# Two-layer relational graph network with neighbour sums, self products and layer normalisation

A Trainium2 kernel in raw Bass, and a series of changes to it. Each change is traced through the code, then its result is given.

Edges are handled in groups of eight 128-edge chunks: Pool gathers source rows by indirect DMA into eight `rows` slots, PE multiplies them with one-hot destination windows of 16 nodes, and DVE adds each window into `acc`. In the first layer PE also forms per-edge basis weights, ACT copies the sums to `zsb` and `project` applies the bases; the second layer sums plain rows. When `in_order` holds, each layer runs in one pass and finished quads of four node tiles are normalised and stored while later groups still run; otherwise the Else path sweeps the windows repeatedly. After a first copy from `tps[0]`, index columns go from `src_t` to the eight slots of `idx` on ACT, counted by `idx_ready`. Semaphores order the engines: `gathered` per slot, `z_done`, `z_copied`, `y_done` and `group_added` per group, and the `n1`/`n2` counters per quad.

## The inputs

The reference program's inputs, by name, type and shape:

~~~text
x: float32 [12500, 128]
src: int32 [212500]
dst: int32 [212500]
edge_type_16: int32 [212500]
L0_gnn_weight: float32 [8, 128, 128]
L0_gnn_w_comp: float32 [16, 8]
L0_gnn_h_bias: float32 [128]
L1_gnn_W_neigh: float32 [128, 128]
L1_gnn_W_self: float32 [128, 128]
L1_gnn_b_self: float32 [128]
~~~

## The kernel

This version passes the check below. Parts that the changes do not touch are left out, as marked.

~~~python
import concourse.bass as bass
from concourse import mybir
from contextlib import ExitStack
F32 = mybir.dt.float32
I32 = mybir.dt.int32
ALU = mybir.AluOpType
ACT = mybir.ActivationFunctionType
AX = mybir.AxisListType.X
DVE_ONLY = [mybir.EngineType.DVE]
P = 128
WIN = 16
CPG = 8
UNROLL = 8
SLOTS = 8
AHEAD = 4
TPH = 4
QUAD = TPH * P
LAST = 3
LAG = 3
FAR = 65536.0
EPS = 1e-5
def gnn_kernel(nc, x_in, src, dst, etype, weight, w_comp, h_bias, w_neigh, w_self, b_self, x1_rows, out):
    n_nodes, d = x_in.shape
    (n_edges,) = src.shape
    n_bases = weight.shape[0]
    n_rels = w_comp.shape[0]
    assert d == P and n_rels * CPG == P and weight.shape[1] == d and weight.shape[2] == d
    group_edges = CPG * P
    full_chunks = n_edges // P
    rest_edges = n_edges - full_chunks * P
    etiles = -(-n_edges // (P * P))
    chunks = etiles * P
    groups = chunks // CPG
    bodies = groups // UNROLL
    last_tile_chunks = full_chunks - (etiles - 1) * P
    assert 0 < last_tile_chunks < P and rest_edges > 0 and groups % UNROLL == 0
    last_group = groups - 1
    last_group_chunks = full_chunks - last_group * CPG
    assert 0 < last_group_chunks < CPG
    ntiles = -(-n_nodes // P)
    full_ntiles = n_nodes // P
    rest_nodes = n_nodes - full_ntiles * P
    tiles_p = -(-ntiles // UNROLL) * UNROLL
    nodes_p = tiles_p * P
# ... lines 45 to 47 left out
    HALF = UNROLL // 2
    ctx = ExitStack()
    with ctx:
        def sb(name, shape, dt=F32):
            return ctx.enter_context(nc.sbuf_tensor(name, shape, dt))
        def pb(name, shape):
            return ctx.enter_context(nc.psum_tensor(name, shape, F32))
        def sem(name):
            return ctx.enter_context(nc.semaphore(name))
# ... lines 57 to 188 left out
        with nc.Block() as block:
# ... lines 190 to 210 left out
            def _(pool):
                nc.gpsimd.iota(lane_i[:, :], pattern=[[1, WIN]], base=0, channel_multiplier=0).then_inc(s_const, 1)
                nc.gpsimd.iota(part_i[:, :], pattern=[[0, 1]], base=0, channel_multiplier=1).then_inc(s_const, 1)
                nc.gpsimd.iota(due_i[:, :], pattern=[[2 * QUAD, etiles]], base=(1 - LAG) * QUAD,
                               channel_multiplier=0).then_inc(s_const, 1)
                nc.gpsimd.memset(ident[:, :], 0.0).then_inc(s_pl, 1)
                pool.wait_ge(s_pl, 1)
                nc.gpsimd.affine_select(out=ident[:, :], in_=ident[:, :], compare_op=ALU.not_equal, fill=1.0, base=0,
                                        pattern=[[-1, P]], channel_multiplier=1).then_inc(s_const, 1)
                nc.gpsimd.memset(wc_blk[:, :, :], 0.0).then_inc(s_blk0, 1)
                nc.gpsimd.memset(src_t[:, chunks:chunks + SLOTS * CPG], 0).then_inc(s_const, 1)
                pool.wait_ge(w1.idx_ready, 1)
                for s in range(AHEAD):
                    for c in range(CPG):
                        pool.indirect_dma_start(
                            out=rows[:, s, c, :], out_offset=None, in_=x_in,
                            in_offset=bass.IndirectOffsetOnAxis(ap=idx[:, s, c:c + 1], axis=0)).then_inc(first_in[s], 16)
            @block.scalar
            def _(act):
                act.wait_ge(s_first, 16)
                nc.scalar.copy(work3, src_i[:, 0, :]).then_inc(s_firstf, 1)
                act.wait_ge(s_firstt, 1)
                nc.scalar.copy(idx[:, :, :].rearrange("p s c -> p (s c)"), tps[0][:, 0, 0:SLOTS * CPG]).then_inc(w1.idx_ready, SLOTS)
                act.wait_ge(s_ids, 96)
                nc.scalar.copy(work0, src_i).then_inc(s_srcf, 1)
                act.wait_ge(s_bias, 16)
                part = nodes_p // len(quads)
                for k, (q, m) in enumerate(quads):
                    act.wait_ge(s_tr, k + 1)
                    nc.scalar.copy(src_t[:, q * P:(q + m) * P], tps[0][:, 0:m, :]).then_inc(s_trc, 1)
                    nc.scalar.copy(acc[:, 0, k * part:(k + 1) * part], bias_col[:, 0:1].to_broadcast([P, part])).then_inc(s_set, 1)
                act.wait_ge(s_dl, 1)
                nc.scalar.activation(std[:, 0:1], onesm[:, 0:1], ACT.Sqrt).then_inc(s_al, 1)
                act.wait_ge(s_al, 1)
                act.wait_ge(s_set, len(quads))
            @block.vector
            def _(dve):
# ... lines 248 to 253 left out
                nc.vector.tensor_copy(lane[:, :], lane_i[:, :])
                nc.vector.tensor_scalar(rel_of_p_i[:, :], part_i[:, :], n_rels - 1, None, ALU.bitwise_and).then_inc(s_dl, 1)
                nc.vector.tensor_copy(due[:, :], due_i[:, :]).then_inc(s_dl, 1)
                nc.vector.tensor_copy(late[:, 0:1], part_i[:, :]).then_inc(s_dl, 1)
# ... lines 258 to 260 left out
                dve.wait_ge(s_dl, 4)
                nc.vector.tensor_scalar(due[:, :], due[:, :], late[:, 1:2], None, ALU.add).then_inc(s_dl, 1)
                dve.wait_ge(s_dl, 5)
                nc.vector.tensor_scalar(late[:, 1:2], late[:, 0:1], float(P - LAST * CPG), float(last_quad * QUAD),
# ... lines 265 to 272 left out
                dve.wait_ge(s_dl, 9)
                nc.vector.tensor_scalar(lo, lo, float(n_nodes), None, ALU.min).then_inc(s_lo, 1)
                dve.wait_ge(s_lo, 1)
                nc.vector.tensor_tensor(work2, work1, lo.unsqueeze(2).to_broadcast([P, etiles, P]),
# ... lines 277 to 300 left out
                nc.vector.tensor_copy(span[0:1, 0:1], flags[0:1, 0:1]).then_inc(s_dl, 1)
                nc.vector.tensor_scalar(flags[0:1, 2:3], flags[0:1, 0:1], float(WIN), None, ALU.is_lt).then_inc(s_dl, 1)
                dve.wait_ge(s_dl, 18)
                nc.vector.scalar_tensor_tensor(out=span[0:1, 1:2], in0=flags[0:1, 1:2], scalar=0.0,
# ... lines 305 to 309 left out
            def _(pe):
                pe.wait_ge(s_const, 4)
                pe.wait_ge(s_firstf, 1)
                nc.tensor.transpose(tps[0][:, 0, :], work3, ident[:, :]).then_inc(s_firstt, 1)
                pe.wait_ge(w1.idx_ready, SLOTS)
                pe.wait_ge(s_relf, 1)
                pe.wait_ge(s_srcf, 1)
# ... lines 317 to 335 left out
                nc.tensor.matmul(lbank[0][0:1, 0, :], wide, ident[:, :], start=True, stop=True)
                nc.tensor.matmul(lbank[0][0:1, 1, :], late[:, 0:1], ident[:, :], start=True, stop=True).then_inc(s_rowp, 1)
                for k, (q, m) in enumerate(quads):
                    if k:
# ... lines 340 to 343 left out
        nc.all_engine_barrier()
        span_v = nc.values_load(span[0:1, 0:1], min_val=0, max_val=n_nodes - 1,
                                skip_runtime_bounds_check_because="a difference of two node numbers")
        in_order = nc.values_load(span[0:1, 1:2], min_val=0, max_val=1,
                                  skip_runtime_bounds_check_because="a comparison's result")
        def gather_groups(pool, w, table, first=0):
            def body(i, us):
                for u in us:
                    s = u % SLOTS
                    pool.wait_ge(w.idx_ready, i * UNROLL + u + 1)
                    pool.sem_inc(w.turn, 1)
                    real = CPG
                    if isinstance(i, int) and i * UNROLL + u == last_group:
                        real = last_group_chunks + 1
                    for c in range(real):
                        pool.indirect_dma_start(
                            out=rows[:, s, c, :], out_offset=None, in_=table,
                            in_offset=bass.IndirectOffsetOnAxis(ap=idx[:, s, c:c + 1], axis=0)
                        ).then_inc(w.gathered[s], 16 if c < real - 1 else 16 * (CPG - real + 1))
            body(0, range(first, UNROLL))
            with pool.Fori(1, bodies - 1) as i:
                body(i, range(UNROLL))
            body(bodies - 1, range(UNROLL))
        def forget_gathers(pool, w):
            for s in range(SLOTS):
                pool.wait_ge(w.gathered[s], groups // SLOTS * 16 * CPG)
            pool.dma_reset(range(w.gathered[0].num, w.gathered[-1].num + 1))
        def stage_first_indices(w):
            for s in range(SLOTS):
                nc.scalar.copy(idx[:, s, :], src_t[:, s * CPG:(s + 1) * CPG]).then_inc(w.idx_ready, 1)
        def stage_indices(w, i, u):
            nc.scalar.copy(idx[:, u % SLOTS, :],
                           src_t[:, bass.ds((i * UNROLL + u + SLOTS) * CPG, CPG)]).then_inc(w.idx_ready, 1)
        def rows_in(pe, w, i, u):
            pe.wait_ge(w.gathered[u % SLOTS], (i * (UNROLL // SLOTS) + u // SLOTS + 1) * 16 * CPG)
        def make_onehot(i, u):
            r = rel_t[:, bass.ds((i * UNROLL + u) * CPG, CPG)]
            return nc.vector.tensor_tensor(oh1[:, u % 2], r.unsqueeze(2).to_broadcast([P, CPG, WIN]),
                                           lane[:, :].unsqueeze(1).to_broadcast([P, CPG, WIN]), ALU.is_equal)
        def add_group(dve, w, i, u, ready, kinds):
            _, starts = nc.values_load_multi_w_load_instructions(
                base[0:1, bass.ds((i * UNROLL + u) * CPG, CPG)], engines=DVE_ONLY, min_val=0, max_val=n_nodes,
                skip_runtime_bounds_check_because="clamped to the number of nodes, and acc is padded")
            dve.wait_ge(ready, i * UNROLL + u + 1 + 2)
            dve.wait_ge(w.group_added, i * UNROLL + u + 2)
            for c in range(CPG):
                target = acc[:, 0:kinds, bass.ds(starts[c], WIN)]
                if c:
                    dve.wait_ge(w.rmw, i * (UNROLL * (CPG - 1)) + u * (CPG - 1) + c)
                add = nc.vector.tensor_tensor(target, target, yps[u % 2][:, 0:kinds, c, :], ALU.add)
                add.then_inc(w.rmw if c < CPG - 1 else w.group_added, 1)
        def next_sweep(dve, w):
            nc.vector.tensor_scalar(lane[:, :], lane[:, :], float(WIN), None, ALU.add).then_inc(w.moved, 1)
            nc.vector.tensor_scalar(base[0:1, :], base[0:1, :], float(WIN), float(n_nodes), ALU.add,
                                    ALU.min).then_inc(w.moved, 1)
            dve.wait_ge(w.moved, 2)
        def load_relations_by_body(sp, w):
            def relations(i, h, count):
                for q in range(count):
                    g0 = (i * UNROLL + h * HALF + q) * group_edges
                    one = etype[g0:g0 + group_edges] if isinstance(g0, int) else etype[bass.ds(g0, group_edges)]
                    sp.dma_start(erep[:, h, q, :],
                                 one.rearrange("(c e) -> c e", c=CPG).unsqueeze(1).to_broadcast([CPG, n_rels, P])
                                 ).then_inc(w.relations_in[h], 16)
            def last_half():
                e0 = full_chunks * P
                part = last_group_chunks * n_rels
                sp.dma_start(erep[part:part + n_rels, 1, HALF - 1, 0:rest_edges],
                             etype[e0:n_edges].rearrange("(c e) -> c e", c=1).to_broadcast([n_rels, rest_edges])
                             ).then_inc(w.relations_tail, 16)
                sp.wait_ge(w.relations_tail, 16)
                relations(bodies - 1, 1, HALF - 1)
                g0 = last_group * group_edges
                sp.dma_start(erep[0:part, 1, HALF - 1, :],
                             etype[g0:e0].rearrange("(c e) -> c e", e=P).unsqueeze(1)
                             .to_broadcast([last_group_chunks, n_rels, P])).then_inc(w.relations_in[1], 16)
            def load(i):
                first = isinstance(i, int) and i == 0
                last = isinstance(i, int) and i == bodies - 1
                for h in range(2):
                    if not first:
                        sp.wait_ge(w.eoh_ready, i * 2 + h - 1)
                    if last and h:
                        last_half()
                    else:
                        relations(i, h, HALF)
            return load
        def copy_sums(act, w, i, u):
            act.wait_ge(w.y_done, i * UNROLL + u + 1)
            act.wait_ge(w.z_done, i * UNROLL + u + 1 + 2)
            nc.scalar.copy(zsb[:, u % 2], zps[u % 2][:, :, :, :]).then_inc(w.z_copied, 1)
            stage_indices(w, i, u)
        def scale_onehot(dve, w, i, u):
            g = i * UNROLL + u
            h = u // HALF
            if u % HALF == 0:
                dve.wait_ge(w.wc_ready, i * 2 + h + 1)
                dve.wait_ge(w.relations_in[h], (i + 1) * 16 * HALF)
                nc.vector.tensor_scalar(eoh[:, h], erep[:, h], rel_of_p[:, 0:1], None,
                                        ALU.is_equal).then_inc(w.eoh_ready, 1)
            make_onehot(i, u).then_inc(w.onehot, 1)
            dve.wait_ge(w.z_done, g + 1)
            dve.wait_ge(w.wc_ready, i * 2 + h + 1 + 2)
            dve.wait_ge(w.onehot, g + 1)
            nc.vector.tensor_tensor(
                a[:, u % 2], oh1[:, u % 2].unsqueeze(2).to_broadcast([P, CPG, n_bases, WIN]),
                wcp[:, h, u % HALF, :].rearrange("p (c b) -> p c b", c=CPG).unsqueeze(3)
                .to_broadcast([P, CPG, n_bases, WIN]), ALU.mult).then_inc(w.a_ready, 1)
        def basis_sums(pe, w, i, u):
            g = i * UNROLL + u
            h = u // HALF
            if u % HALF == 0:
                pe.wait_ge(w.a_ready, g + 1)
                pe.wait_ge(w.eoh_ready, i * 2 + h + 1)
                for q in range(HALF):
                    last = nc.tensor.matmul(wcp[:, h, q, :], eoh[:, h, q, :],
                                            wc_blk[:, :, :].rearrange("p c b -> p (c b)"), start=True, stop=True)
                last.then_inc(w.wc_ready, 1)
            pe.wait_ge(w.z_copied, g + 1)
            pe.wait_ge(w.a_ready, g + 1 + 1)
            rows_in(pe, w, i, u)
            for c in range(CPG):
                last = nc.tensor.matmul(zps[u % 2][:, c], rows[:, u % SLOTS, c, :], a[:, u % 2, c],
                                        start=True, stop=True)
            last.then_inc(w.z_done, 1)
        def project(pe, w, i, u):
            g = i * UNROLL + u
# ... lines 471 to 475 left out
            last.then_inc(w.y_done, 1)
        def free_slot(act, w, i, u):
            act.wait_ge(w.z_done, i * UNROLL + u + 1 + 2)
            stage_indices(w, i, u)
        def plain_onehot(dve, w, i, u):
            dve.wait_ge(w.z_done, i * UNROLL + u + 1)
            make_onehot(i, u).then_inc(w.a_ready, 1)
        def plain_sums(pe, w, i, u):
# ... lines 484 to 488 left out
            for c in range(CPG):
                last = nc.tensor.matmul(yps[u % 2][:, 0, c], rows[:, u % SLOTS, c, :], oh1[:, u % 2, c],
                                        start=True, stop=True)
            last.then_inc(w.z_done, 1)
        def load_rows(sp, n, k, table):
            sp.wait_ge(n.added, k + 1)
            sp.dma_start(xin[:, 0], table[bass.ds(k * QUAD, QUAD), :].rearrange("(t p) f -> p t f", p=P)
                         ).then_inc(n.loaded, 16)
        def load_late_rows(sp, n, table):
            k = last_quad - 1
            sp.dma_start(xin[:, 1], table[k * QUAD:(k + 1) * QUAD, :].rearrange("(t p) f -> p t f", p=P)
                         ).then_inc(n.loaded_late, 16)
        def load_last_rows(sp, n, table, after):
            sp.wait_ge(n.added, after + 2)
            sp.dma_start(xin[:, 0, 0, :], table[last_quad * QUAD:full_ntiles * P, :]).then_inc(n.loaded, 16)
            sp.dma_start(xin[0:rest_nodes, 0, 1, :], table[full_ntiles * P:n_nodes, :]).then_inc(n.loaded, 16)
        def stage_sums(act, n, k, m=TPH):
            act.wait_ge(n.product, k + 1)
            nc.scalar.copy(stage[:, 0:m], acc[:, 0, bass.ds(k * QUAD, m * P)]).then_inc(n.staged, 1)
        def stage_means(dve, n, k, m=TPH):
            dve.wait_ge(n.product, k + 1)
# ... lines 510 to 517 left out
        def turn_sums(pe, n, k, m=TPH):
            pe.wait_ge(n.added, k + 1)
            pe.wait_ge(n.staged, k + 1)
            for j in range(m):
                last = nc.tensor.transpose(tps[1][:, j, :], stage[:, j, :], ident[:, :])
            last.then_inc(n.product, 1)
        def turn_x1(pe, n, k, loaded, count, s=0, m=TPH):
            pe.wait_ge(n.xt_ready, k + 1)
            pe.wait_ge(loaded, count)
            for j in range(m):
                last = nc.tensor.transpose(tps[0][:, j, :], xin[:, s, j, :], ident[:, :])
            last.then_inc(n.turned, 1)
        def copy_x1t(act, n, k, m=TPH):
            act.wait_ge(n.product, k + 1)
            act.wait_ge(n.turned, k + 1)
            nc.scalar.copy(xt[:, 0:m, :], tps[0][:, 0:m, :]).then_inc(n.xt_ready, 1)
# ... lines 534 to 559 left out
        def roots(act, n, k):
            act.wait_ge(n.stats, k + 1)
            nc.scalar.activation(std[:, :], mv[:, :, 1], ACT.Sqrt, bias=epst[:, 0:1], scale=1.0).then_inc(n.std, 1)
# ... lines 563 to 569 left out
        def normalise(act, n, k, s=0, m=TPH):
            act.wait_ge(n.factors, k + 1)
            act.sem_inc(n.step_a, 1)
            for j in range(m):
                last = nc.scalar.activation(xout[:, s, j, :], xout[:, s, j, :], ACT.Identity, bias=shift[:, j:j + 1],
                                            scale=rstd[:, j:j + 1])
            last.then_inc(n.norm, 1)
        def store_rows(sp, n, k, table):
            sp.wait_ge(n.norm, k + 2)
            sp.dma_start(table[bass.ds(k * QUAD, QUAD), :].rearrange("(t p) f -> p t f", p=P),
                         xout[:, 0]).then_inc(n.stored, 16)
        def store_late_rows(sp, n, table):
            k = last_quad - 1
            sp.wait_ge(n.norm, k + 2)
            sp.dma_start(table[k * QUAD:(k + 1) * QUAD, :].rearrange("(t p) f -> p t f", p=P),
                         xout[:, 1]).then_inc(n.stored_late, 16)
        def store_last_rows(sp, n, table):
            sp.wait_ge(n.norm, last_quad + 2)
            sp.dma_start(table[last_quad * QUAD:full_ntiles * P, :], xout[:, 0, 0, :]).then_inc(n.stored_late, 16)
            sp.dma_start(table[full_ntiles * P:n_nodes, :], xout[0:rest_nodes, 0, 1, :]).then_inc(n.stored_late, 16)
        assert full_ntiles == last_quad * TPH + 1
        w2 = Sweep("_o2")
        n1, n2 = Norm("_o1"), Norm("_o2")
        with nc.If(in_order):
            degrees_zero = sem("degrees_zero")
            last_tiles = ntiles - last_quad * TPH
            late_quad = last_quad - 1
            assert bodies - LAG == late_quad
            with nc.Block() as block:
                @block.sync
                def _(sp):
                    load = load_relations_by_body(sp, w1)
                    for i in range(LAG + 1):
                        load(i)
                    load_rows(sp, n1, 0, x_in)
                    load_late_rows(sp, n1, x_in)
                    with sp.Fori(LAG + 1, bodies - 1) as i:
                        load(i)
                        load_rows(sp, n1, i - LAG, x_in)
                        store_rows(sp, n1, i - LAG - 1, x1_rows)
                    load(bodies - 1)
                    load_rows(sp, n1, late_quad - 1, x_in)
                    store_rows(sp, n1, late_quad - 2, x1_rows)
                    load_last_rows(sp, n1, x_in, late_quad - 1)
                    store_rows(sp, n1, late_quad - 1, x1_rows)
                    store_late_rows(sp, n1, x1_rows)
                    store_last_rows(sp, n1, x1_rows)
                    sp.wait_ge(n1.stored, (late_quad + 1) * 16)
                    sp.wait_ge(n1.stored_late, 48)
                    load_rows(sp, n2, 0, x1_rows)
                    load_late_rows(sp, n2, x1_rows)
                    with sp.Fori(0, late_quad - 1) as k:
                        load_rows(sp, n2, k + 1, x1_rows)
                        store_rows(sp, n2, k, out)
                    load_last_rows(sp, n2, x1_rows, late_quad - 1)
                    store_rows(sp, n2, late_quad - 1, out)
                    store_late_rows(sp, n2, out)
                    store_last_rows(sp, n2, out)
                    sp.wait_ge(n2.stored, (late_quad + 1) * 16)
                    sp.wait_ge(n2.stored_late, 48)
                @block.gpsimd
                def _(pool):
                    gather_groups(pool, w1, x_in, first=AHEAD)
                    pool.wait_ge(n1.stored, (late_quad + 1) * 16)
                    pool.wait_ge(n1.stored_late, 48)
                    pool.sem_inc(w1.turn, 1)
                    gather_groups(pool, w2, x1_rows[0:n_nodes, :])
                @block.scalar
                def _(act):
                    act.sem_inc(w1.z_copied, 2)
                    act.sem_inc(n1.norm, 1)
                    def layer1(i, quads_too, end=False):
                        k = i - LAG
                        for u in range(UNROLL):
                            if u == UNROLL - LAST + 1 and end:
                                roots(act, n1, late_quad)
                            copy_sums(act, w1, i, u)
                            if u == UNROLL - LAST + 1 and end:
                                normalise(act, n1, late_quad, 1)
                            if not quads_too:
                                continue
                            if u == 0:
                                act.wait_ge(w1.group_added, i * UNROLL + 2)
                                stage_sums(act, n1, k)
                            if u == 3:
                                roots(act, n1, k)
                            if u == 5:
                                normalise(act, n1, k)
                            if u == UNROLL - LAST and end:
                                act.wait_ge(w1.group_added, groups - LAST + 2)
                                stage_sums(act, n1, late_quad)
                    with act.Fori(0, LAG) as i:
                        layer1(i, False)
                    with act.Fori(LAG, bodies - 1) as i:
                        layer1(i, True)
                    layer1(bodies - 1, True, end=True)
                    act.wait_ge(w1.idx_ready, groups + SLOTS)
                    stage_first_indices(w2)
                    act.wait_ge(w1.group_added, groups + 2)
                    stage_sums(act, n1, last_quad, last_tiles)
                    roots(act, n1, last_quad)
                    normalise(act, n1, last_quad, 0, last_tiles)
                    act.sem_inc(n2.xt_ready, 1)
                    act.sem_inc(n2.norm, 1)
                    act.wait_ge(n1.norm, last_quad + 2)
                    act.sem_inc(n1.start, 1)
                    def layer2(i, quads_too, end=False):
                        k = i - LAG
                        for u in range(UNROLL):
                            if u == 1 and quads_too:
                                copy_x1t(act, n2, k)
                            if u == 5 and quads_too:
                                roots(act, n2, k)
                            if u == 6 and quads_too:
                                normalise(act, n2, k)
                            free_slot(act, w2, i, u)
                            if u == UNROLL - LAST and end:
                                copy_x1t(act, n2, late_quad)
                            if u == UNROLL - 1 and end:
                                roots(act, n2, late_quad)
                    with act.Fori(0, LAG) as i:
                        layer2(i, False)
                    with act.Fori(LAG, bodies - 1) as i:
                        layer2(i, True)
                    layer2(bodies - 1, True, end=True)
                    normalise(act, n2, late_quad, 1)
                    copy_x1t(act, n2, last_quad, last_tiles)
                    roots(act, n2, last_quad)
                    normalise(act, n2, last_quad, 0, last_tiles)
                @block.vector
                def _(dve):
                    dve.sem_inc(w1.a_ready, 1)
                    dve.sem_inc(w1.group_added, 2)
                    dve.sem_inc(n1.added, 1)
                    dve.sem_inc(n1.stored, 16)
                    def zero_quad(k):
                        nc.vector.tensor_copy(acc[:, 0, bass.ds(k * QUAD, QUAD)],
                                              zero[:, 0:1].to_broadcast([P, QUAD])).then_inc(n1.zeroed, 1)
                    def layer1(i, quads_too, end=False):
                        k = i - LAG
                        for u in range(UNROLL):
                            scale_onehot(dve, w1, i, u)
                            if u == UNROLL - LAST + 2 and end:
                                tile_factors(dve, n1, late_quad)
                            if u:
                                add_group(dve, w1, i, u - 1, w1.y_done, 1)
                            if u == 2 and quads_too:
                                free_rows_out(dve, n1, k)
# ... lines 718 to 743 left out
                    dve.sem_inc(n2.stored, 16)
                    def layer2(i, quads_too, end=False):
                        k = i - LAG
                        for u in range(UNROLL):
# ... lines 748 to 758 left out
                            if u == UNROLL - LAST and end:
                                dve.wait_ge(w2.group_added, groups - LAST + 2)
                                stage_means(dve, n2, late_quad)
                            if u == UNROLL - 1 and end:
                                add_rows(dve, n2, late_quad, n2.loaded_late, 16, 1)
                                tile_stats(dve, n2, late_quad, 1)
                        add_group(dve, w2, i, UNROLL - 1, w2.z_done, 2)
                    with dve.Fori(0, LAG) as i:
                        layer2(i, False)
                    with dve.Fori(LAG, bodies - 1) as i:
                        layer2(i, True)
                    layer2(bodies - 1, True, end=True)
                    tile_factors(dve, n2, late_quad)
                    dve.wait_ge(w2.group_added, groups + 2)
                    stage_means(dve, n2, last_quad, last_tiles)
                    dve.wait_ge(n2.stored, (late_quad + 1) * 16)
                    add_rows(dve, n2, last_quad, n2.loaded, (late_quad + 2) * 16, 0, last_tiles)
                    tile_stats(dve, n2, last_quad, 0, last_tiles)
                    tile_factors(dve, n2, last_quad)
                @block.tensor
                def _(pe):
                    pe.sem_inc(w1.wc_ready, 2)
                    pe.sem_inc(w1.z_done, 2)
                    pe.sem_inc(w1.y_done, 2)
                    pe.sem_inc(n1.product, 1)
                    def layer1(i, quads_too, end=False):
                        for u in range(UNROLL):
                            basis_sums(pe, w1, i, u)
                            project(pe, w1, i, u)
                            if u == 1 and quads_too:
                                turn_sums(pe, n1, i - LAG)
                            if u == UNROLL - LAST and end:
                                turn_sums(pe, n1, late_quad)
                    with pe.Fori(0, LAG) as i:
                        layer1(i, False)
                    with pe.Fori(LAG, bodies - 1) as i:
                        layer1(i, True)
                    layer1(bodies - 1, True, end=True)
                    turn_sums(pe, n1, last_quad, last_tiles)
                    pe.wait_ge(n1.added, last_quad + 2)
                    pe.sem_inc(w2.z_done, 2)
                    pe.sem_inc(n2.product, 1)
                    def layer2(i, quads_too, end=False):
                        k = i - LAG
                        for u in range(UNROLL):
                            plain_sums(pe, w2, i, u)
                            if u == 0 and quads_too:
                                turn_x1(pe, n2, k, n2.loaded, (k + 1) * 16)
                            if u == 3 and quads_too:
                                both_products(pe, n2, k)
                            if u == UNROLL - LAST and end:
                                turn_x1(pe, n2, late_quad, n2.loaded_late, 16, 1)
                            if u == UNROLL - LAST + 1 and end:
                                both_products(pe, n2, late_quad)
                    with pe.Fori(0, LAG) as i:
                        layer2(i, False)
                    with pe.Fori(LAG, bodies - 1) as i:
                        layer2(i, True)
                    layer2(bodies - 1, True, end=True)
                    turn_x1(pe, n2, last_quad, n2.loaded, (late_quad + 2) * 16, 0, last_tiles)
                    both_products(pe, n2, last_quad, last_tiles)
        with nc.Else():
            w, n = w2, n1
            base_kept = sem("base_kept")
            last_tiles = ntiles - last_quad * TPH
            with nc.Block() as block:
                @block.gpsimd
                def _(pool):
                    for s in range(AHEAD):
                        pool.wait_ge(first_in[s], 16 * CPG)
                @block.vector
                def _(dve):
                    nc.vector.tensor_copy(base0[0:1, :], base[0:1, :]).then_inc(base_kept, 1)
                    dve.wait_ge(base_kept, 1)
            nc.all_engine_barrier()
            with nc.Fori(0, span_v + 1, WIN):
                with nc.Block() as block:
                    @block.sync
                    def _(sp):
                        load = load_relations_by_body(sp, w)
                        load(0)
                        with sp.Fori(1, bodies - 1) as i:
                            load(i)
                        load(bodies - 1)
                    @block.gpsimd
                    def _(pool):
                        gather_groups(pool, w, x_in)
                        forget_gathers(pool, w)
                    @block.scalar
                    def _(act):
                        act.sem_inc(w.z_copied, 2)
                        stage_first_indices(w)
                        with act.Fori(0, bodies) as i:
                            for u in range(UNROLL):
                                copy_sums(act, w, i, u)
                    @block.vector
                    def _(dve):
                        dve.sem_inc(w.a_ready, 1)
                        dve.sem_inc(w.group_added, 2)
                        with dve.Fori(0, bodies) as i:
                            for u in range(UNROLL):
                                scale_onehot(dve, w, i, u)
                                if u:
                                    add_group(dve, w, i, u - 1, w.y_done, 1)
                            add_group(dve, w, i, UNROLL - 1, w.y_done, 1)
                        dve.wait_ge(w.group_added, groups + 2)
                        next_sweep(dve, w)
                    @block.tensor
                    def _(pe):
                        pe.sem_inc(w.wc_ready, 2)
                        pe.sem_inc(w.z_done, 2)
                        pe.sem_inc(w.y_done, 2)
                        with pe.Fori(0, bodies) as i:
                            for u in range(UNROLL):
                                basis_sums(pe, w, i, u)
                                project(pe, w, i, u)
# ... lines 875 to 877 left out
                def _(act):
                    act.sem_inc(n.norm, 1)
                    with act.Fori(0, last_quad) as k:
                        stage_sums(act, n, k)
                        roots(act, n, k)
                        normalise(act, n, k)
                    stage_sums(act, n, last_quad, last_tiles)
                    roots(act, n, last_quad)
                    normalise(act, n, last_quad, 0, last_tiles)
                @block.tensor
                def _(pe):
                    pe.sem_inc(n.product, 1)
                    with pe.Fori(0, last_quad) as k:
                        turn_sums(pe, n, k)
                    turn_sums(pe, n, last_quad, last_tiles)
                @block.vector
                def _(dve):
                    dve.sem_inc(n.added, 1)
                    dve.sem_inc(n.stored, 16)
                    nc.vector.tensor_copy(base[0:1, :], base0[0:1, :]).then_inc(n.start, 1)
                    nc.vector.tensor_copy(lane[:, :], lane_i[:, :])
                    with dve.Fori(0, last_quad) as k:
                        free_rows_out(dve, n, k)
                        add_rows(dve, n, k, n.loaded, (k + 1) * 16)
                        tile_stats(dve, n, k)
                        tile_factors(dve, n, k)
                    dve.wait_ge(n.stored, (last_quad + 1) * 16)
                    add_rows(dve, n, last_quad, n.loaded, (last_quad + 2) * 16, 0, last_tiles)
                    tile_stats(dve, n, last_quad, 0, last_tiles)
                    tile_factors(dve, n, last_quad)
                @block.gpsimd
                def _(pool):
                    pool.wait_ge(n.start, 1)
                    def zero_both(k):
                        pool.wait_ge(n.product, k + 2)
                        pool.sem_inc(n.step_p, 1)
                        nc.gpsimd.tensor_copy(acc[:, :, bass.ds(k * QUAD, QUAD)],
                                              zero[:, 0:1].unsqueeze(2).to_broadcast([P, 2, QUAD]))
                    with pool.Fori(0, last_quad) as k:
                        zero_both(k)
                    zero_both(last_quad)
                @block.sync
                def _(sp):
                    with sp.Fori(0, last_quad) as k:
                        load_rows(sp, n, k, x_in)
                        store_rows(sp, n, k, x1_rows)
                    load_last_rows(sp, n, x_in, last_quad - 1)
                    store_last_rows(sp, n, x1_rows)
                    sp.wait_ge(n.stored, (last_quad + 1) * 16)
                    sp.wait_ge(n.stored_late, 32)
            nc.all_engine_barrier(sems_to_clear=n.all)
            with nc.Fori(0, span_v + 1, WIN):
                with nc.Block() as block:
                    @block.gpsimd
                    def _(pool):
                        gather_groups(pool, w, x1_rows[0:n_nodes, :])
                        forget_gathers(pool, w)
                    @block.scalar
                    def _(act):
                        stage_first_indices(w)
                        with act.Fori(0, bodies) as i:
                            for u in range(UNROLL):
                                free_slot(act, w, i, u)
                    @block.vector
                    def _(dve):
                        dve.sem_inc(w.group_added, 2)
                        with dve.Fori(0, bodies) as i:
                            for u in range(UNROLL):
                                plain_onehot(dve, w, i, u)
                                if u:
                                    add_group(dve, w, i, u - 1, w.z_done, 2)
                            add_group(dve, w, i, UNROLL - 1, w.z_done, 2)
                        dve.wait_ge(w.group_added, groups + 2)
                        next_sweep(dve, w)
                    @block.tensor
                    def _(pe):
                        pe.sem_inc(w.z_done, 2)
                        with pe.Fori(0, bodies) as i:
                            for u in range(UNROLL):
                                plain_sums(pe, w, i, u)
# ... lines 958 to 960 left out
                def _(act):
                    act.sem_inc(n.norm, 1)
                    act.sem_inc(n.xt_ready, 1)
                    with act.Fori(0, last_quad) as k:
                        copy_x1t(act, n, k)
                        roots(act, n, k)
                        normalise(act, n, k)
                    copy_x1t(act, n, last_quad, last_tiles)
                    roots(act, n, last_quad)
                    normalise(act, n, last_quad, 0, last_tiles)
                @block.tensor
                def _(pe):
                    pe.sem_inc(n.product, 1)
                    with pe.Fori(0, last_quad) as k:
                        turn_x1(pe, n, k, n.loaded, (k + 1) * 16)
                        both_products(pe, n, k)
                    turn_x1(pe, n, last_quad, n.loaded, (last_quad + 2) * 16, 0, last_tiles)
                    both_products(pe, n, last_quad, last_tiles)
                @block.vector
                def _(dve):
                    dve.sem_inc(n.added, 1)
                    dve.sem_inc(n.stored, 16)
                    with dve.Fori(0, last_quad) as k:
                        stage_means(dve, n, k)
                        free_rows_out(dve, n, k)
                        add_rows(dve, n, k, n.loaded, (k + 1) * 16)
                        tile_stats(dve, n, k)
                        tile_factors(dve, n, k)
                    stage_means(dve, n, last_quad, last_tiles)
                    dve.wait_ge(n.stored, (last_quad + 1) * 16)
                    add_rows(dve, n, last_quad, n.loaded, (last_quad + 2) * 16, 0, last_tiles)
                    tile_stats(dve, n, last_quad, 0, last_tiles)
                    tile_factors(dve, n, last_quad)
                @block.sync
                def _(sp):
                    with sp.Fori(0, last_quad) as k:
                        load_rows(sp, n, k, x1_rows)
                        store_rows(sp, n, k, out)
                    load_last_rows(sp, n, x1_rows, last_quad - 1)
                    store_last_rows(sp, n, out)
                    sp.wait_ge(n.stored, (last_quad + 1) * 16)
                    sp.wait_ge(n.stored_late, 32)
_INS = ["x", "src", "dst", "edge_type_16", "L0_gnn_weight", "L0_gnn_w_comp", "L0_gnn_h_bias", "L1_gnn_W_neigh",
        "L1_gnn_W_self", "L1_gnn_b_self"]
def kernel(**inputs):
# ... lines 1006 to 1011 left out
    for name in _INS:
        a = _np.ascontiguousarray(inputs[name])
        arrays[f"in_{name}_dram"] = a
        args.append(nc.dram_tensor(f"in_{name}_dram", a.shape, _mybir.dt.from_np(a.dtype), kind="ExternalInput").ap())
    n_nodes, d = inputs["x"].shape
    step = P * UNROLL
    x1_rows = nc.dram_tensor("x1_rows", (-(-n_nodes // step) * step, d), F32, kind="Internal").ap()
    out = nc.dram_tensor("out_dram", (n_nodes, d), F32, kind="ExternalOutput").ap()
# ... lines 1020 to 1023 left out
~~~

## The check

Each version is built for the chip and then run in the instruction-level simulator with its race detector on. The run must end, and the outputs must be finite and agree with the reference within bounds. A version can fail by a data race (a PSUM bank conflict among them), a semaphore race, a deadlock, NaN or inf, wrong values, a read of memory that it has not written, or a refusal by the build. The simulator fills memory that was never written with NaN and refuses most reads of bytes that still belong to an earlier tile.

## Change 1, to the kernel above

~~~diff
--- before.py
+++ after.py
@@ -12,7 +12,7 @@
 CPG = 8
 UNROLL = 8
 SLOTS = 8
-AHEAD = 4
+AHEAD = 8
 TPH = 4
 QUAD = TPH * P
 LAST = 3
@@ -364,6 +364,18 @@
             with pool.Fori(1, bodies - 1) as i:
                 body(i, range(UNROLL))
             body(bodies - 1, range(UNROLL))
+        def gather_in_line(pool, w, table, first=0):
+            for g in range(first, groups):
+                if g >= SLOTS:
+                    pool.wait_ge(w.z_done, g - SLOTS + 1 + 2)
+                pool.sem_inc(w.turn, 1)
+                real = last_group_chunks + 1 if g == last_group else CPG
+                for c in range(real):
+                    k = g * CPG + c
+                    pool.indirect_dma_start(
+                        out=rows[:, g % SLOTS, c, :], out_offset=None, in_=table,
+                        in_offset=bass.IndirectOffsetOnAxis(ap=src_t[:, k:k + 1], axis=0)
+                    ).then_inc(w.gathered[g % SLOTS], 16 if c < real - 1 else 16 * (CPG - real + 1))
         def forget_gathers(pool, w):
             for s in range(SLOTS):
                 pool.wait_ge(w.gathered[s], groups // SLOTS * 16 * CPG)
@@ -428,11 +440,12 @@
                     else:
                         relations(i, h, HALF)
             return load
-        def copy_sums(act, w, i, u):
+        def copy_sums(act, w, i, u, indices=True):
             act.wait_ge(w.y_done, i * UNROLL + u + 1)
             act.wait_ge(w.z_done, i * UNROLL + u + 1 + 2)
             nc.scalar.copy(zsb[:, u % 2], zps[u % 2][:, :, :, :]).then_inc(w.z_copied, 1)
-            stage_indices(w, i, u)
+            if indices:
+                stage_indices(w, i, u)
         def scale_onehot(dve, w, i, u):
             g = i * UNROLL + u
             h = u // HALF
@@ -629,11 +642,11 @@
                     sp.wait_ge(n2.stored_late, 48)
                 @block.gpsimd
                 def _(pool):
-                    gather_groups(pool, w1, x_in, first=AHEAD)
+                    gather_in_line(pool, w1, x_in, first=AHEAD)
                     pool.wait_ge(n1.stored, (late_quad + 1) * 16)
                     pool.wait_ge(n1.stored_late, 48)
                     pool.sem_inc(w1.turn, 1)
-                    gather_groups(pool, w2, x1_rows[0:n_nodes, :])
+                    gather_in_line(pool, w2, x1_rows[0:n_nodes, :])
                 @block.scalar
                 def _(act):
                     act.sem_inc(w1.z_copied, 2)
@@ -663,8 +676,6 @@
                     with act.Fori(LAG, bodies - 1) as i:
                         layer1(i, True)
                     layer1(bodies - 1, True, end=True)
-                    act.wait_ge(w1.idx_ready, groups + SLOTS)
-                    stage_first_indices(w2)
                     act.wait_ge(w1.group_added, groups + 2)
                     stage_sums(act, n1, last_quad, last_tiles)
                     roots(act, n1, last_quad)
@@ -682,7 +693,6 @@
                                 roots(act, n2, k)
                             if u == 6 and quads_too:
                                 normalise(act, n2, k)
-                            free_slot(act, w2, i, u)
                             if u == UNROLL - LAST and end:
                                 copy_x1t(act, n2, late_quad)
                             if u == UNROLL - 1 and end:
~~~

The change raises AHEAD to 8, makes the in-order path gather through an unrolled gather_in_line that reads indices from src_t, and drops the staging of idx for the second layer. Two things are to be checked: whether the wait on w.z_done holds each rows slot until its last matmul has read it, and whether copy_sums overwrites idx only after the AHEAD gathers have read it.

From group 8 on, `gather_in_line` waits for `w.z_done` at g - 5. PE adds 2 at the start and then one per group, on the last of the eight matmuls that read `rows[:, u % SLOTS, c, :]`, in `basis_sums` and in `plain_sums`. The count g - 5 therefore means that groups 0 to g - 8 are finished, since MATMULs complete in program order. Layer 2's first eight groups skip this wait, but Pool has waited for `n1.stored_late` at 48, and the last two of those stores follow `w1.group_added` at `groups + 2`. Each slot is held until it has been read.

`copy_sums` writes `idx` slot g % 8 after `w.z_done` reaches g + 3. For g below 8 those matmuls passed `rows_in` at 128, the 8 × 16 of that slot's prologue gathers (`first_in` must name `w1.gathered`, or the kernel above would stop at group 0), so the indices have been read. Later gathers read `src_t`, filled before `nc.all_engine_barrier()`. The rewrite eight groups on is ordered too: PE's group g + 8 waits for `w.z_copied` at g + 9, which includes the copy of group g + 6, behind group g's write in ACT's strict FIFO.

Verdict: it passes the check.

Result: the version passed the check.

## Change 2, on top of change 1

~~~diff
--- before.py
+++ after.py
@@ -12,7 +12,7 @@
 CPG = 8
 UNROLL = 8
 SLOTS = 8
-AHEAD = 8
+AHEAD = 4
 TPH = 4
 QUAD = TPH * P
 LAST = 3
@@ -656,7 +656,7 @@
                         for u in range(UNROLL):
                             if u == UNROLL - LAST + 1 and end:
                                 roots(act, n1, late_quad)
-                            copy_sums(act, w1, i, u)
+                            copy_sums(act, w1, i, u, False)
                             if u == UNROLL - LAST + 1 and end:
                                 normalise(act, n1, late_quad, 1)
                             if not quads_too:
~~~

The change sets AHEAD back to 4 and stops the in-order first layer from staging indices into idx. Two things are to be checked: whether src_t and rows slots 4 to 7 are ready when gather_in_line issues its first groups without a wait on w1.z_done, and whether no remaining wait in the in-order path needs w1.idx_ready above SLOTS.

ACT writes `src_t` in the `quads` loop, each copy ahead of one that increments `s_set`; ACT's queue is strict FIFO, its last line is `act.wait_ge(s_set, len(quads))`, and `nc.all_engine_barrier()` follows. Pool's first in-line gather therefore finds `src_t` written. The prologue now gathers into slots 0 to 3, and `first=AHEAD` starts at group 4. Groups 4 to 7 fall under g < SLOTS and are the first gathers into slots 4 to 7. The matmuls that read those slots are held by `rows_in` until `w1.gathered[g]` is 128. Group 8 waits for `w1.z_done` at 3, so group 0 has left slot 0.

`w1.idx_ready` gets 8 from the prologue's copy into `idx`; `copy_sums(act, w1, i, u, False)` adds nothing. `pool.wait_ge(w1.idx_ready, 1)` and `pe.wait_ge(w1.idx_ready, SLOTS)` in the prologue are both met by 8. `gather_in_line` waits on `w.z_done` instead, and `gather_groups` is called only in the Else path, where `w` is `w2` and `copy_sums` keeps `indices=True`. All 32 reads of `idx` on the in-order path come from that single write.

Verdict: it passes the check.

Result: the version passed the check.

## Change 3, on top of change 2

~~~diff
--- before.py
+++ after.py
@@ -642,11 +642,11 @@
                     sp.wait_ge(n2.stored_late, 48)
                 @block.gpsimd
                 def _(pool):
-                    gather_in_line(pool, w1, x_in, first=AHEAD)
+                    gather_groups(pool, w1, x_in, first=AHEAD)
                     pool.wait_ge(n1.stored, (late_quad + 1) * 16)
                     pool.wait_ge(n1.stored_late, 48)
                     pool.sem_inc(w1.turn, 1)
-                    gather_in_line(pool, w2, x1_rows[0:n_nodes, :])
+                    gather_groups(pool, w2, x1_rows[0:n_nodes, :])
                 @block.scalar
                 def _(act):
                     act.sem_inc(w1.z_copied, 2)
@@ -676,6 +676,8 @@
                     with act.Fori(LAG, bodies - 1) as i:
                         layer1(i, True)
                     layer1(bodies - 1, True, end=True)
+                    act.wait_ge(w1.idx_ready, groups + SLOTS)
+                    stage_first_indices(w2)
                     act.wait_ge(w1.group_added, groups + 2)
                     stage_sums(act, n1, last_quad, last_tiles)
                     roots(act, n1, last_quad)
~~~

The change returns both in-order layers to gather_groups and puts back the scalar engine's wait on w1.idx_ready with stage_first_indices(w2). Two things are to be checked: whether w1.idx_ready rises far enough for gather_groups and for the wait on groups + SLOTS, and whether w2.idx_ready rises for every second-layer group that gather_groups waits for.

`w1.idx_ready` gets SLOTS = 8 from the prologue's copy. The first layer's `copy_sums(act, w1, i, u, False)` skips `stage_indices`, so ACT adds nothing. `gather_groups(pool, w1, x_in, first=AHEAD)` waits for `i * UNROLL + u + 1`: 5, 6, 7 and 8 pass in body 0. Body 1 opens with group 8, which needs 9, and Pool stops at 8.

PE's group 8 then waits in `rows_in` for `w1.gathered[0]` at 256, where only group 0's 128 have arrived. `w1.z_done` rests at 2 + 8 = 10, and ACT's `copy_sums` for group 8 needs 11. Pool waits for indices, PE for Pool's rows, ACT for PE, and ACT would stage nothing even if it moved. The wait for `groups + SLOTS` lies further down ACT's stream, is not reached, and could not be met by 8.

The second layer has the same fault: `stage_first_indices(w2)` gives `w2.idx_ready` 8, and ACT's `layer2` calls no `free_slot`, so that `gather_groups` would also stop at group 8. It comes later in Pool's program, so the first layer deadlocks first.

Verdict: it deadlocks.

Result: the version deadlocked.

~~~text
DeadlockException: Deadlock detected!
simulate(): machine quiescent with 38 timeline(s) still parked — deadlock:
  The program has branches, so an instruction said to be still to come may never run.
  Core 0: PL is stuck at I-695 (EventSemaphore, just before kernel.py:359): idx_ready_o1 (Sem100) is 8 and must be >= 9. Everything found on this core that adds
~~~

## Change 4, on top of change 1

~~~diff
--- before.py
+++ after.py
@@ -656,7 +656,7 @@
                         for u in range(UNROLL):
                             if u == UNROLL - LAST + 1 and end:
                                 roots(act, n1, late_quad)
-                            copy_sums(act, w1, i, u)
+                            copy_sums(act, w1, i, u, False)
                             if u == UNROLL - LAST + 1 and end:
                                 normalise(act, n1, late_quad, 1)
                             if not quads_too:
~~~

The change passes False to copy_sums in the in-order first layer, so that layer no longer copies indices from src_t into idx. Two things are to be checked: whether nothing left in the in-order path waits for w1.idx_ready beyond SLOTS or reads idx past the AHEAD gathers, and whether the Else path's copy_sums still stages what its gather_groups waits for on w.idx_ready.

The one copy that now fills `idx` on the in-order path carries `.then_inc(w1.idx_ready, SLOTS)`, so 8 arrive together. The prologue's `pool.wait_ge(w1.idx_ready, 1)` and `pe.wait_ge(w1.idx_ready, SLOTS)` are met by that. Pool's 64 prologue gathers, AHEAD = 8 slots of eight, read `idx`; `gather_in_line` starts at group 8 with offsets from `src_t[:, k:k + 1]` and waits for `w.z_done` at g - 5, which PE raises. With False, `copy_sums` still issues the copy into `zsb` with its `w.z_copied` increment, which `basis_sums` waits for. Only the write of `idx` goes, and the in-order path has no reader left for it.

In the Else path `w` is `w2`, and the call is `copy_sums(act, w, i, u)` with `indices=True`. `stage_first_indices(w)` brings `w.idx_ready` to 8, and group g's `copy_sums` to g + 9. `gather_groups` needs g + 9 for group g + 8, the group that reads that write. The write itself follows `w.z_done` at g + 3, hence `rows_in` at the slot's full count, so the earlier gathers have read their indices. The second Else layer stages through `free_slot`, which calls `stage_indices` directly.

Verdict: it passes the check.

Result: the version passed the check.
